# Setup phase of the cross-attention kernel: PSUM bank assignment of the projection groups, and placement and timing of the tanh-gate broadcast

A Trainium2 kernel in raw Bass, reviewed for correctness before it was run.

## The reference

~~~python
import numpy as np
import jax
import jax.numpy as jnp
def _softmax(x, axis=-1):
    return jax.nn.softmax(x, axis=axis)
def _gelu(x):
    return jax.nn.gelu(x, approximate=True)
def _silu(x):
    return jax.nn.silu(x)
def _sigmoid(x):
    return jax.nn.sigmoid(x)
def _layernorm(x, axis=-1, eps=1e-05):
    m = jnp.mean(x, axis=axis, keepdims=True)
    v = jnp.var(x, axis=axis, keepdims=True)
    return (x - m) / jnp.sqrt(v + eps)
def _scatter_add(tgt, idx, src, axis=0):
    return tgt.at[idx].add(src)
def _segment_sum(src, seg, n):
    return jax.ops.segment_sum(src, seg, n)
kernel_name = 'mk_flamingo_gated_d1_seqx_r4_1cbab5'
def setup_inputs(seed: int=0):
    np.random.seed(seed)
    _w = jnp.asarray
    def _rec_inputs():
        import jax
        import jax.numpy as jnp
        _rk = jax.random.key(seed)
        x = -0.0002928 + 1 * jax.random.normal(jax.random.fold_in(_rk, 1), (2, 1024, 256), jnp.float32)
        _lenS = 1024 - jax.random.randint(jax.random.fold_in(_rk, 7), (2,), 0, max(1, 1024 // 4) + 1, jnp.int32)
        _lenS2 = 64 - jax.random.randint(jax.random.fold_in(_rk, 8), (2,), 0, max(1, 64 // 4) + 1, jnp.int32)
        _ctx_1024P = jax.random.normal(jax.random.fold_in(_rk, 11), (2, 16, 256), jnp.float32)
        _ctx_1024c = jax.random.dirichlet(jax.random.fold_in(_rk, 511), 0.3 * jnp.ones((16,), jnp.float32), (2, 64))
        _ctx_1024t = jnp.einsum('bsk,bkd->bsd', _ctx_1024c, _ctx_1024P)
        _ctx_1024t = _ctx_1024t * jax.lax.rsqrt(jnp.mean(jnp.square(_ctx_1024t)) + 1e-12) * 0.953939
        ctx_1024 = -1.39393e-06 + 0.999914 * (_ctx_1024t + 0.3 * jax.random.normal(jax.random.fold_in(_rk, 611), (2, 64, 256), jnp.float32))
        _g = jax.random.normal(jax.random.fold_in(_rk, 9001), (2, 1), jnp.float32)
        _g = jnp.sign(_g) * jnp.maximum(jnp.abs(_g), 1.0) + (_g == 0) * 1.0
        g_xattn = _g[0]
        g_ffn = _g[1]
        return (x, ctx_1024, g_xattn, g_ffn)
    x, ctx_1024, g_xattn, g_ffn = _rec_inputs()
    def _L0_xattn_setup():
        import jax, jax.numpy as jnp
        import numpy as np
        B, N, D_MODEL, H, DH = (2, 512, 256, 16, 64)
        SCALE = DH ** (-0.5)
        key = jax.random.key(seed)
        ks = jax.random.split(key, 6)
        def lin(k, fan_in, shape):
            return jax.random.normal(k, shape, dtype=jnp.float32) / np.sqrt(fan_in)
        return {'x': jax.random.normal(ks[0], (B, N, D_MODEL), dtype=jnp.float32), 'context': jax.random.normal(ks[1], (B, N, D_MODEL), dtype=jnp.float32), 'Wq': lin(ks[2], D_MODEL, (D_MODEL, H * DH)), 'Wk': lin(ks[3], D_MODEL, (D_MODEL, H * DH)), 'Wv': lin(ks[4], D_MODEL, (D_MODEL, H * DH)), 'Wo': lin(ks[5], H * DH, (H * DH, D_MODEL)), 'bo': jnp.zeros((D_MODEL,), dtype=jnp.float32)}
    _L0_xattn_all = _L0_xattn_setup()
    _L0_xattn_in = {k: v for k, v in _L0_xattn_all.items() if k in ('Wq', 'Wk', 'Wv', 'Wo', 'bo')}
    del _L0_xattn_all
    def _L0_ffn_setup():
        import jax, jax.numpy as jnp
        import numpy as np
        B, T, H = (8, 512, 256)
        F = 1024
        E = 8
        TOP_K = 2
        key = jax.random.key(seed)
        ks = jax.random.split(key, 6)
        s_h = 1.0 / np.sqrt(H)
        s_f = 1.0 / np.sqrt(F)
        return {'hidden_states': jax.random.normal(ks[0], (B, T, H), dtype=jnp.float32), 'gate_w': jax.random.uniform(ks[1], (H, E), minval=-s_h, maxval=s_h, dtype=jnp.float32), 'w1': jax.random.uniform(ks[2], (E, H, F), minval=-s_h, maxval=s_h, dtype=jnp.float32), 'b1': jax.random.uniform(ks[3], (E, F), minval=-s_h, maxval=s_h, dtype=jnp.float32), 'w2': jax.random.uniform(ks[4], (E, F, H), minval=-s_f, maxval=s_f, dtype=jnp.float32), 'b2': jax.random.uniform(ks[5], (E, H), minval=-s_f, maxval=s_f, dtype=jnp.float32)}
    _L0_ffn_all = _L0_ffn_setup()
    _L0_ffn_in = {k: v for k, v in _L0_ffn_all.items() if k in ('gate_w', 'w1', 'b1', 'w2', 'b2')}
    del _L0_ffn_all
    return {'x': x, 'ctx_1024': ctx_1024, 'g_xattn': g_xattn, 'g_ffn': g_ffn, 'L0_xattn_Wq': _L0_xattn_in['Wq'], 'L0_xattn_Wk': _L0_xattn_in['Wk'], 'L0_xattn_Wv': _L0_xattn_in['Wv'], 'L0_xattn_Wo': _L0_xattn_in['Wo'], 'L0_xattn_bo': _L0_xattn_in['bo'], 'L0_ffn_gate_w': _L0_ffn_in['gate_w'], 'L0_ffn_w1': _L0_ffn_in['w1'], 'L0_ffn_b1': _L0_ffn_in['b1'], 'L0_ffn_w2': _L0_ffn_in['w2'], 'L0_ffn_b2': _L0_ffn_in['b2']}
def reference(x, ctx_1024, g_xattn, g_ffn, L0_xattn_Wq, L0_xattn_Wk, L0_xattn_Wv, L0_xattn_Wo, L0_xattn_bo, L0_ffn_gate_w, L0_ffn_w1, L0_ffn_b1, L0_ffn_w2, L0_ffn_b2):
    import jax
    import jax.numpy as jnp
    def _L0_xattn_ref(x, context, Wq, Wk, Wv, Wo, bo):
        import jax, jax.numpy as jnp
        import numpy as np
        B, N, D_MODEL, H, DH = (2, 512, 256, 16, 64)
        SCALE = DH ** (-0.5)
        b, n, _ = x.shape
        m = context.shape[1]
        q = (x @ Wq).reshape(b, n, H, DH)
        k = (context @ Wk * SCALE).reshape(b, m, H, DH)
        v = (context @ Wv).reshape(b, m, H, DH)
        scores = jnp.einsum('bihd,bjhd->bhij', q, k)
        attn = jax.nn.softmax(scores, axis=-1)
        out = jnp.einsum('bhij,bjhd->bihd', attn, v)
        out = out.reshape(b, n, H * DH)
        return out @ Wo + bo
    def _L0_ffn_ref(hidden_states, gate_w, w1, b1, w2, b2):
        import jax, jax.numpy as jnp
        import numpy as np
        B, T, H = (8, 512, 256)
        F = 1024
        E = 8
        TOP_K = 2
        b, t, h = hidden_states.shape
        seq_rep = hidden_states.mean(axis=1)
        router_logits = seq_rep @ gate_w
        probs = jax.nn.softmax(router_logits.astype(jnp.float32), axis=-1)
        top_w, top_i = jax.lax.top_k(probs, TOP_K)
        top_w = top_w / top_w.sum(axis=-1, keepdims=True)
        top_w = top_w.astype(hidden_states.dtype)
        combine = jnp.zeros((b, E), dtype=hidden_states.dtype)
        combine = combine.at[jnp.arange(b)[:, None], top_i].set(top_w)
        out = jnp.zeros_like(hidden_states)
        for e in range(E):
            hmid = jax.nn.gelu(jnp.einsum('bth,hf->btf', hidden_states, w1[e]) + b1[e], approximate=False)
            y = jnp.einsum('btf,fh->bth', hmid, w2[e]) + b2[e]
            out = out + combine[:, e][:, None, None] * y
        return out
    x = x + jnp.tanh(g_xattn[0]) * _L0_xattn_ref(_layernorm(x, axis=-1), ctx_1024, L0_xattn_Wq, L0_xattn_Wk, L0_xattn_Wv, L0_xattn_Wo, L0_xattn_bo)
    x = x + jnp.tanh(g_ffn[0]) * _L0_ffn_ref(_layernorm(x, axis=-1), L0_ffn_gate_w, L0_ffn_w1, L0_ffn_b1, L0_ffn_w2, L0_ffn_b2)
    return x
_drawn_inputs = setup_inputs
def setup_inputs(seed=0):
    import zlib
    import numpy as np
    out = dict(_drawn_inputs(seed))
    spreads = {'L0_xattn_bo': (0.0, 0.1)}
    factors = {'L0_ffn_b1': 7.112, 'L0_ffn_b2': 5.272}
    for name, (base, spread) in spreads.items():
        noise = np.random.default_rng([zlib.crc32(name.encode()), seed]).standard_normal(out[name].shape)
        drawn = base * np.exp(spread * noise) if base else spread * noise
        out[name] = jnp.asarray(drawn.astype(out[name].dtype))
    for name, factor in factors.items():
        out[name] = (out[name] * factor).astype(out[name].dtype)
    return out
~~~

## The kernel before

This version passed the check below.

Parts that the change does not touch are left out, as marked.

~~~python
import concourse.bass as bass
from concourse import mybir
from contextlib import ExitStack
def gated_cross_attention_moe_kernel(nc, x, xT, ctx_tokens, g_xattn, g_ffn, Wq, Wk, Wv, Wo, bo,
                                     gate_w, w1, b1, w2, b2, out):
    f32 = mybir.dt.float32
    f32r = mybir.dt.float32r
    u32 = mybir.dt.uint32
    i32 = mybir.dt.int32
    ALU = mybir.AluOpType
    ACT = mybir.ActivationFunctionType
    AX = mybir.AxisListType.X
    ds = bass.ds
    P = 128
    B, M, D = ctx_tokens.shape
    S = out.shape[0] // B
    HD = 2 * Wv.shape[-1]
    DH = 64
    H = HD // DH
    E, _, F = w1.shape
    TOP = 2
    NT = B * S // P
    TB = S // P
    KD = D // P
    NP = HD // P
    NF = F // P
    HM = H * M
    CH = 512
    NCH = S // CH
    BANK = 512
    NQ = B * TOP
    SCALE = DH ** -0.5
    EPS = 1e-5
    LEAD, LAG = 2, 3
# ... lines 35 to 65 left out
    gg = place("gg", [1, 2])
    tg_row = place("tg_row", [1, 2])
    tg = place("tg", [P, 2])
    mx = place("mx", [P, 2, H])
    sm = place("sm", [P, 2, H])
# ... lines 71 to 85 left out
    b2m = place("b2m", [P, KD, E])
    ones_row = place("ones_row", [1, P])
    iota = place("iota", [P, E])
    b1sel = place("b1sel", [P, B, TOP, NF])
# ... lines 90 to 154 left out
    with stack:
        ps = stack.enter_context(nc.psum_tensor("ps", [P, 8, BANK], f32))
        def sem(name):
            return stack.enter_context(nc.semaphore(name))
# ... lines 159 to 169 left out
        bias_done = sem("bias_done")
        tanh_done, tg_spread, tg_ready = sem("tanh_done"), sem("tg_spread"), sem("tg_ready")
        grp_done, grp_act, grp_dve = sem("grp_done"), sem("grp_act"), sem("grp_dve")
        grp_hi = sem("grp_hi")
# ... lines 174 to 186 left out
        stat_out, stat_in, xT_raw, xT_ready = (sem(n) for n in ("stat_out", "stat_in", "xT_raw", "xT_ready"))
        y_rstd, x_rstd, xn_by_dve, w1_first = sem("y_rstd"), sem("x_rstd"), sem("xn_by_dve"), sem("w1_first")
        staged_w1 = [sem("staged_w1_0"), sem("staged_w1_1")]
        staged_half = [sem("staged_half_0"), sem("staged_half_1")]
        staged_w2 = [sem("staged_w2_0"), sem("staged_w2_1")]
        w_hi_done, w_lo_done = sem("w_hi_done"), sem("w_lo_done")
        h_done, gelu_done, hhi_ready, hlo_ready, w2_done = (
            sem(n) for n in ("h_done", "gelu_done", "hhi_ready", "hlo_ready", "w2_done"))
        FREE_BANKS, FREE_GELS, FREE_SPLITS = 2, 4, 4
        PIECES0 = 4
        Y_AT = {5: 8, 6: 9, 7: 10, 8: 15}
        Y_BETWEEN = {4: 11, 5: 12, 6: 13, 7: 14}
        MEANS_AT, PICK_AT, SHARES_AT = 8, 10, 11
        LOGITS = [2, 7]
        EARLY = {NT: (0, 1), NT + 1: (2,)}
        EARLY_BANK = [2, 3, 7]
        OWN_BANK = 5
        def behind(q, c):
            return 4 if q == 0 and c == 0 else 2
        def staged(q):
            return 16 * (q // TOP + q % TOP)
        BETWEEN = range(4, NF)
        PIECES_ACT = [0, 0, 0, 0, 2, 1, 1, 1] + [0, 0, 0, 1] + [0, 0, 2, 2, 2, 2, 2, 0]
        PIECES_DVE = [0, 0, 0, 0, 0, 0, 0, 0] + [0, 1, 2, 2] + [0, 1, 1, 1, 2, 2, 2, 2]
        assert sum(PIECES_ACT) == sum(PIECES_DVE) == NCH * NF
        def place_of(c, f, between=False):
            return f if c == 0 and not between else f + NF - BETWEEN[0] if between else NF + len(BETWEEN) + f
        def pieces(table, q, c, f, between=False):
            if q + 1 == NQ:
                return []
            if q > 0:
                return [(c, f)]
            n = place_of(c, f, between)
            return [(i // NF, i % NF) for i in range(sum(table[:n]), sum(table[:n + 1]))]
        T_END = NT - CH // P
        TILE_BANK = [2, 3, 6, 7]
        B2_MIX_AT, B2_ROW_AT, B2_BANK = 6, 7, 7
        def by_tokens(q, c):
            return q >= TOP and c == NCH - 1
        FINISH_AT = (1, 1)
        def back_pair(q, c, f):
            return {(TOP, 0, 1): 0, (TOP, 0, 2): 1, (TOP, 0, 3): 2, (TOP, 0, 4): 3,
                    (NQ - 1, 1, 3): 4, (NQ - 1, 1, 4): 5}.get((q, c, f))
        def back_bank(pair):
            return 6 + pair % 2 if pair < TB // 2 else pair - TB // 2
        def sum_is_through(eng, b, c):
            eng.wait_ge(w2_done, ((b * TOP + TOP - 1) * NCH + c + 1) * NF + FREE_SPLITS)
            if b > 0:
                eng.wait_ge(oTT_done, (b - 1) * (TB // 2) + (c + 1) * (TB // 2 // NCH))
        def over_chunks(eng, q, body):
            if q != 1:
                for c in range(NCH):
                    body(c)
            else:
                with eng.Fori(0, NCH) as c:
                    body(c)
        oT0_ready, oT1_ready, oTT_done, x2_done, stored = (
            sem(n) for n in ("oT0_ready", "oT1_ready", "oTT_done", "x2_done", "stored"))
        A0, V0 = [("A", i) for i in range(8)], [("vT", 0), ("vT", 1)] + [("VW", i) for i in range(4)]
        LATE = {5: ("VW", 4), 7: ("VW", 6)}
        late_groups = [(kind, i + odd) for kind, i in LATE.values() for odd in range(2)]
        setup_groups = [("ctxT", 0), ("kT", 0), ("kT", 1)]
        groups = setup_groups + A0 + V0 + late_groups
        number = {g: n for n, g in enumerate(groups)}
        GRP_BANK = dict(zip(groups, [0, 1, 2, 3, 4, 5, 6, 0, 1, 3, 4, 2, 6, 4, 5, 0, 6] + [0, 1] * len(LATE)))
        assert all(s % 2 == 1 for s in LATE)
        GRP_BEFORE = {g: next((h for h in reversed(groups[:n]) if GRP_BANK[h] == GRP_BANK[g]), None)
                      for n, g in enumerate(groups)}
        ACT_READS = [("kT", 0), ("kT", 1), ("vT", 0)]
        reader = {}
        counts = {"act": 0, "dve": 0}
        for kind, i in groups:
            who = "act" if (kind, i) in ACT_READS else "dve"
            counts[who] += 1
            reader[(kind, i)] = (who, counts[who])
        HI_AT = {g: n + 1 for n, g in enumerate(g for g in groups if g[0] in ("A", "VW"))}
        def a_part(w, i):
            half, ct, odd = i // 4, i // 2 % 2, i % 2
            return w[:, ct, :].rearrange("p (b u m x) -> p u m b x", b=B, u=4, x=M)[:, 2 * half + odd, :, :, :]
        def wait_group_read(eng, kind, i):
            who, n = reader[(kind, i)]
            eng.wait_ge(grp_act if who == "act" else grp_dve, n)
        STEPS = list(range(-LEAD, NT + LAG))
        Y_WITH_X = {8: 0, 9: 1, 10: 2, 11: 3, 12: 4, 13: 6}
        Y_AFTER = {12: 5, 13: 7}
        Y_FIRST, Y_WHILE = 7, {8: 1, 9: 2, 10: 3}
        ROUTE0 = 14
        Y_PARTS = [(0, 4), (4, 8), (8, 12), (12, 16)]
        X_PARTS = [(0, TB // 2), (TB // 2, TB), (TB, NT)]
        X_BY_DVE = X_PARTS[1][0]
        SPREAD_PARTS = [(XT0, TB), (TB, NT)]
        x_stat = [nc.dram_tensor(f"x_stat_{i}", (2, P, t1 - t0), f32, kind="Internal").ap()
                  for i, (t0, t1) in enumerate(SPREAD_PARTS)]
        def x_raw(t):
            return xs[0][:, t - XT0, :, :] if t < XT1 else xs[1][:, t - XT1, :, :]
        def run_steps(step):
            for s in STEPS:
                step(s, s % 2)
        def active(t):
            return 0 <= t < NT
        def wait_pos(eng, s, v):
            if v > 0:
                eng.wait_ge(s, v)
        block = stack.enter_context(nc.Block())
        @block.sync
        def _(sp):
            def load_x(i, b, t0, t1):
                sp.dma_start(xt[:, b * TB + t0:b * TB + t1, :], x_block(b, t0, t1)).then_inc(ld_x[i], 16)
            sp.dma_start(ctx_sb[:, :], ctx_tokens.rearrange("b m d -> (b m) d")).then_inc(ld_ctx, 16)
            load_x(0, 0, 0, 2)
            sp.dma_start(wk_sb[:, :, HD // 2:HD], Wk[1].rearrange("k p n -> p k n")).then_inc(ld_wk[1], 16)
            load_x(1, 0, 2, TB // 2)
            for half in range(2):
                blocks = slice(half * NP // 2, (half + 1) * NP // 2)
                sp.dma_start(wqT[:, blocks, :], Wq[half]).then_inc(ld_wq[half], 16)
            for half in range(2):
                cols = slice(half * HD // 2, (half + 1) * HD // 2)
                sp.dma_start(wv_sb[:, :, cols], Wv[half].rearrange("k p n -> p k n")).then_inc(ld_wv[half], 16)
            load_x(2, 0, TB // 2, TB)
            sp.dma_start(wo_sb[:, :, :], Wo.rearrange("(k p) n -> p k n", p=P)).then_inc(ld_wo, 16)
            sp.dma_start(bo_rows[:, :], bo.rearrange("(o n) -> o n", o=1).broadcast_to([M, D])).then_inc(ld_bo, 16)
            load_x(3, 1, 0, TB)
            sp.wait_ge(grp_done, number[("kT", 1)] + 1)
            sp.dma_start(xs[0][:, :, :, :], xT[0:P * (XT1 - XT0) * D].rearrange("(p t k i) -> p t k i", p=P, k=KD, i=P)).then_inc(xT_raw, 16)
            sp.dma_start(xs[1][:, :, :, :], xT[P * (XT1 - XT0) * D:P * (NT - XT0) * D].rearrange("(p t k i) -> p t k i", p=P, k=KD, i=P)).then_inc(xT_raw, 16)
            sp.dma_start(gate_sb[:, :, :], gate_w.rearrange("(k p) e -> p k e", p=P)).then_inc(ld_gate, 16)
            sp.dma_start(b1T[:, :, :], b1.rearrange("e (f p) -> p e f", p=P), allow_slow_non_contiguous=True).then_inc(ld_b12, 16)
            sp.dma_start(b2T[:, :, :], b2.rearrange("e (k p) -> p e k", p=P), allow_slow_non_contiguous=True).then_inc(ld_b12, 16)
            sp.dma_start(b2_rows[:, :], b2[:, :]).then_inc(ld_b2, 16)
            sp.wait_ge(grp_done, number[("vT", 1)] + 1)
            for i, (t0, t1) in enumerate(SPREAD_PARTS):
# ... lines 318 to 321 left out
                sp.dma_start(spread[i][:, :, :, :].rearrange("p r i t -> p (r i t)"),
                             x_stat[i].rearrange("(o r) i t -> o (r i t)", o=1).broadcast_to([P, 2 * P * (t1 - t0)])).then_inc(stat_in, 16)
            sp.wait_ge(grp_done, len(groups))
            for q in range(NQ):
                b, slot = q // TOP, q % TOP
# ... lines 327 to 352 left out
        def _(pool):
            nc.gpsimd.memset(ident[:, :], 0.0).then_inc(zeros_ready, 1)
            pool.wait_ge(zeros_ready, 1)
            nc.gpsimd.affine_select(out=ident[:, :], in_=ident[:, :], compare_op=ALU.not_equal, fill=1.0,
                                    base=0, pattern=[[-1, P]], channel_multiplier=1).then_inc(ident_ready, 1)
            nc.gpsimd.memset(ones_row[:, :], 1.0).then_inc(rows_ready, 1)
            for e in range(E):
                last = nc.gpsimd.memset(iota[:, e:e + 1], float(e))
# ... lines 361 to 378 left out
            def y_head(i):
                newton_head(*Y_PARTS[i], ve_y, len(X_PARTS) + i + 1)
            def y_rstds(i, times):
                newton(*Y_PARTS[i], rstd2, times)
# ... lines 383 to 434 left out
            for t in range(TB, NT):
                if t == Y_PARTS[3][0]:
                    pool.wait_ge(guess_ready, len(X_PARTS) + 4)
                pool.wait_ge(yT_done, t - 1)
                nc.gpsimd.tensor_tensor(yb[:, t % 2, :], xt[:, t, :], mean2[:, t:t + 1].broadcast_to([P, D]),
# ... lines 440 to 444 left out
        def _(act):
# ... lines 446 to 468 left out
            act.wait_ge(rows_ready, 1)
            nc.scalar.activation(warm[:, 0:1], ones_row[:, 0:1], ACT.Exp)
            act.wait_ge(ld_g, 32)
            nc.scalar.activation(tg_row[:, :], gg[:, :], ACT.Tanh).then_inc(tanh_done, 1)
            def group(kind, i):
                n = number[(kind, i)]
                bank = ps[:, GRP_BANK[(kind, i)], :]
                if kind in ("kT", "vT"):
                    act.wait_ge(grp_done, n + 1)
# ... lines 478 to 484 left out
                if kind == "VW":
                    if i % 4 == 0:
                        act.wait_ge(bias_done, i // 4 + 1)
                    else:
                        act.wait_ge(grp_done, n + 1)
                    act.wait_ge(tg_ready, 1)
                    nc.scalar.activation(vw[:, 2 * i:2 * i + 2, 0:D], bank.rearrange("p (m n) -> p m n", m=2),
                                         ACT.Copy, scale=tg[:, 0:1]).then_inc(grp_hi, 1)
            def x_high(t):
                if t < XT0:
# ... lines 495 to 523 left out
            def step(s, par):
# ... lines 525 to 551 left out
                if s == NT:
                    w1_high(1)
                    nc.scalar.activation(warm[:, 1:2], ones_row[:, 0:1], ACT.Gelu)
                if s == NT + 1:
                    w2_high(0)
                if s in LATE:
                    for odd in range(2):
                        group(LATE[s][0], LATE[s][1] + odd)
                if active(s) and s != 1:
                    heads(s)
# ... lines 562 to 582 left out
            for q in range(NQ):
# ... lines 584 to 589 left out
                def chunk(c):
# ... lines 591 to 607 left out
                    if q == 0 and c == 0:
                        for f in BETWEEN:
                            if f in Y_BETWEEN:
                                y_high_1(Y_BETWEEN[f])
                            for pc, pf in pieces(PIECES_ACT, q, c, f, True):
                                weights_high(q, pc, pf)
                over_chunks(act, q, chunk)
        @block.vector
        def _(dve):
# ... lines 617 to 628 left out
                    tt(d, me, mo, ALU.subtract)
                    tt(m, me, mo, ALU.add)
                    link(tt(v, ce, co, ALU.add))
                    ts(m, m, 0.5, None, ALU.mult)
                    tt(d, d, d, ALU.mult)
                    link(ts(v, v, 1.0 / D, EPS, ALU.mult, ALU.add))
                    link(stt(v, d, 0.25, v, ALU.mult, ALU.add))
                    link(ts(r.bitcast(i32), v.bitcast(i32), -0.5, float(0x5F3759DF), ALU.mult, ALU.add))
                for part in (1, 2, 3):
                    if part in parts:
                        link(stt(u, v, -0.5, r, ALU.mult, ALU.mult))
                        link(tt(u, u, r, ALU.mult))
                        link(stt(r, u, 1.5, r, ALU.add, ALU.mult))
            stats_at = [0]
            stats_of = {}
            def x_stats(i, tiles):
                dve.wait_ge(ld_x[i], 16)
                for t in tiles:
                    nc.vector.bn_stats(stats1[:, t, :], xt[:, t, :]).then_inc(stats_done, 1)
                    stats_at[0] += 1
                    stats_of[t] = stats_at[0]
            def x_norm(i):
                t0, t1 = X_PARTS[i]
                dve.wait_ge(stats_done, stats_of[t1 - 1])
                norm(t0, t1, mean1, rstd1, ve_x, range(4) if i == 0 else (0,))
                dve.sem_inc(guess_ready, 1)
            def group(kind, i):
                n = number[(kind, i)]
                bank = ps[:, GRP_BANK[(kind, i)], :]
                if kind == "ctxT":
                    dve.wait_ge(grp_done, n + 1)
                    nc.vector.tensor_copy(ctxT[:, :, :], bank[:, 0:D].rearrange("p (k i) -> p k i", k=KD)).then_inc(grp_dve, 1)
                if kind == "vT":
                    dve.wait_ge(grp_done, n + 1)
                    nc.vector.tensor_copy(vT_sb[:, 4 * i:4 * i + 4, :, :].rearrange("p m b j -> p (m b j)"),
                                          bank).then_inc(grp_dve, 1)
                if kind == "A":
                    dve.wait_ge(grp_hi, HI_AT[(kind, i)])
                    nc.vector.tensor_tensor(a_part(a_lo, i), bank.rearrange("p (m b x) -> p m b x", m=4, b=B),
                                            as_f32(a_part(a_hi, i)), ALU.subtract).then_inc(grp_dve, 1)
                if kind == "VW":
                    dve.wait_ge(tg_ready, 1)
                    dve.wait_ge(grp_hi, HI_AT[(kind, i)])
                    nc.vector.scalar_tensor_tensor(vw[:, 2 * i:2 * i + 2, D:2 * D],
                                                   bank.rearrange("p (m n) -> p m n", m=2), tg[:, 0:1],
                                                   as_f32(vw[:, 2 * i:2 * i + 2, 0:D]), ALU.mult,
                                                   ALU.subtract).then_inc(grp_dve, 1)
            def out_bias(b):
                dve.wait_ge(ld_bo, 16)
                dve.wait_ge(grp_done, number[("VW", 4 * b)] + 1)
                head0 = ps[0:M, GRP_BANK[("VW", 4 * b)], 0:D]
                nc.vector.tensor_tensor(head0, head0, bo_rows[:, :], ALU.add).then_inc(bias_done, 1)
            def x_low(t):
                q = t % 2
                src = ps[:, 7, 0:D].rearrange("p (k i) -> p k i", k=KD)
                dve.wait_ge(xhi_ready, t + 1)
                nc.vector.tensor_tensor(xT_lo[:, q, :, :], src, as_f32(xT_hi[:, q, :, :]),
                                        ALU.subtract).then_inc(xlo_ready, 1)
            nc.vector.memset(warm_w[:, :], 0.0).then_inc(warm_ready, 1)
            dve.sem_inc(hlo_ready, FREE_GELS)
            group("ctxT", 0)
            x_stats(0, range(0, 2))
            x_stats(1, range(2, TB // 2))
            x_norm(0)
            dve.wait_ge(tg_spread, 1)
            nc.vector.tensor_copy(tg[:, :], ps[:, 7, 0:2]).then_inc(tg_ready, 1)
            for g in A0[:6]:
                group(*g)
            x_low(0)
            for g in A0[6:]:
                group(*g)
            x_low(1)
            x_stats(2, range(TB // 2, TB))
            def step(s, par):
                if active(s - LAG):
                    residual(s - LAG)
                    if s != NT + 1:
                        residual_stats(s - LAG)
                if s in (6, 10):
                    y_guess((s - 6) // 4)
                if s in Y_WHILE:
                    y_tile(Y_WHILE[s])
                if s == ROUTE0:
                    route_pick(0)
                t = s - 2
                if active(t):
                    for half in range(2):
                        dve.wait_ge(phi_ready, 2 * t + half + 1)
                        nc.vector.tensor_tensor(pT_lo[:, par, 4 * half:4 * half + 4, :],
                                                ps[:, 4 + half, :].rearrange("p (m i) -> p m i", m=4),
                                                as_f32(pT_hi[:, par, 4 * half:4 * half + 4, :]),
                                                ALU.subtract).then_inc(plo_ready, 1)
                if s == NT + 1:
                    residual_stats(s - LAG)
                t = s - 1
                if active(t):
                    q = (par - 1) % 2
                    dve.wait_ge(exp_done, t + 1)
                    nc.vector.tensor_reduce(sm[:, q, 0:H // 2], sx[:, q, 0:BANK].rearrange("p (h m) -> p h m", m=M),
                                            AX, ALU.add).then_inc(sum_done, 1)
                    dve.wait_ge(sum_done, t + 1)
                    dve.wait_ge(head_done, t + 1)
                    wait_pos(dve, mul_done, 2 * (t - 1))
                    nc.vector.reciprocal(rs[:, q, :], sm[:, q, :]).then_inc(recip_done, 1)
                if s + LEAD == X_BY_DVE:
                    x = s + LEAD
                    dve.wait_ge(x_rstd, 1)
                    dve.wait_ge(xT_done, x - 1)
                    nc.vector.tensor_scalar(xn[:, par, :], xt[:, x, :], mean1[:, x:x + 1], rstd1[:, x:x + 1],
                                            ALU.subtract, ALU.mult).then_inc(xn_by_dve, 1)
                if s == 1:
                    for g in V0[2:5]:
                        group(*g)
                t = s + 1
                if active(t) and t >= 2:
                    q = (par + 1) % 2
                    dve.wait_ge(xhi_ready, t + 1)
                    src = ps[:, 7, 0:D].rearrange("p (k i) -> p k i", k=KD) if t < XT0 else x_raw(t)
                    nc.vector.tensor_tensor(xT_lo[:, q, :, :], src, as_f32(xT_hi[:, q, :, :]),
                                            ALU.subtract).then_inc(xlo_ready, 1)
                if s in Y_WITH_X:
                    y_low(Y_WITH_X[s], 7, D, Y_WITH_X[s] + 1)
                t = s
                if active(t):
                    dve.wait_ge(scores_done, t + 1)
                    sc = ps[:, 2 * par:2 * par + 2, :].rearrange("p a (h m) -> p (a h) m", m=M)
                    nc.vector.tensor_reduce(mx[:, par, :], sc, AX, ALU.max, negate=True).then_inc(max_done, 1)
                    if LATE.get(s) == ("VW", 4):
                        out_bias(1)
                t = s
                if active(t):
                    dve.wait_ge(max_done, t + 1)
                    wait_pos(dve, pT_done, 2 * (t - 1))
                    nc.vector.tensor_tensor(sx[:, par, 0:BANK].rearrange("p (h m) -> p h m", m=M),
                                            sc[:, 0:H // 2, :],
                                            mx[:, par, 0:H // 2].unsqueeze(2).broadcast_to([P, H // 2, M]),
# ... lines 765 to 773 left out
                if s == Y_FIRST:
                    y_tile(0)
                if s in LATE:
                    for odd in range(2):
                        group(LATE[s][0], LATE[s][1] + odd)
                if s in (2, 3):
                    x_stats(3, range(TB + 4 * (s - 2), TB + 4 * (s - 2) + 4))
# ... lines 781 to 835 left out
            def route_shares(b):
# ... lines 837 to 842 left out
                nc.vector.tensor_tensor(b1m[:, :, :, :], b1T[:, :, :].rearrange("p e f -> p f e").unsqueeze(1).broadcast_to([P, TOP, NF, E]),
                                        hot[:, :, :].unsqueeze(2).broadcast_to([P, TOP, NF, E]), ALU.mult)
                link(nc.vector.tensor_scalar(sw, share[:, :], tg[:, 1:2], None, ALU.mult))
                nc.vector.tensor_reduce(b1sel[:, b, :, :], b1m[:, :, :, :], AX, ALU.add)
                nc.vector.tensor_scalar(mix[:, 0, :], hot[:, 0, :], sw[:, 0:1], None, ALU.mult)
# ... lines 848 to 920 left out
            for q in range(NQ):
# ... lines 922 to 925 left out
                def chunk(c):
# ... lines 927 to 944 left out
                    if q == 0 and c == 0:
                        for f in BETWEEN:
                            if f in Y_BETWEEN:
                                y_low_1(Y_BETWEEN[f])
                            for pc, pf in pieces(PIECES_DVE, q, c, f, True):
                                weights_low(q, pc, pf)
                over_chunks(dve, q, chunk)
# ... lines 952 to 958 left out
        def _(pe):
            mm = nc.tensor.matmul
            pe.wait_ge(warm_ready, 1)
            def warm_up(n):
                for _ in range(n):
                    mm(ps[:, 7, 0:P], warm_w[:, :], warm_w[:, :], start=True, stop=True)
            def three(acc, hi_w, lo_w, hi_x, lo_x, start, stop):
                mm(acc, hi_w, hi_x, start=start, stop=False)
                mm(acc, hi_w, lo_x, start=False, stop=False)
                return mm(acc, lo_w, hi_x, start=False, stop=stop)
            def group(kind, i):
                bank = ps[:, GRP_BANK[(kind, i)], :]
                if GRP_BEFORE[(kind, i)]:
                    wait_group_read(pe, *GRP_BEFORE[(kind, i)])
                if kind == "ctxT":
                    pe.wait_ge(ident_ready, 1)
                    pe.wait_ge(ld_ctx, 16)
                    for k in range(KD):
                        last = nc.tensor.transpose(bank[:, k * P:(k + 1) * P], ctx_sb[:, k * P:(k + 1) * P], ident[:, :])
                if kind in ("kT", "vT"):
                    w_sb = wk_sb if kind == "kT" else wv_sb
                    pe.wait_ge(ld_wk[i] if kind == "kT" else ld_wv[i], 16)
                    wait_group_read(pe, "ctxT", 0)
                    for m in range(4):
                        for k in range(KD):
                            c0 = (4 * i + m) * P
                            last = mm(bank[:, m * P:(m + 1) * P], w_sb[:, k, c0:c0 + P], ctxT[:, k, :],
                                      start=(k == 0), stop=(k == KD - 1))
                last.then_inc(grp_done, 1)
            def two_banks(kind, i):
                banks = []
                for odd in range(2):
                    banks.append(ps[:, GRP_BANK[(kind, i + odd)], :])
                    if GRP_BEFORE[(kind, i + odd)]:
                        wait_group_read(pe, *GRP_BEFORE[(kind, i + odd)])
                return banks
            def score_pair(i):
                half, ct = i // 4, i // 2 % 2
                banks = two_banks("A", i)
                wait_group_read(pe, "kT", half)
                pe.wait_ge(ld_wq[half], 16)
                for m in range(4):
                    for odd in range(2):
                        r = slice(odd * DH, (odd + 1) * DH)
                        last = mm(banks[odd][:, m * P:(m + 1) * P], wqT[r, 4 * half + m, ct * P:(ct + 1) * P],
                                  kT_sb[r, 4 * half + m, :, :].rearrange("p b j -> p (b j)"), start=True, stop=True)
                        if m == 3:
                            last.then_inc(grp_done, 1)
            def value_pair(i):
                b, half = i // 4, i // 2 % 2
                banks = two_banks("VW", i)
                pe.wait_ge(ld_wo, 16)
                wait_group_read(pe, "vT", half)
                for c in range(2):
                    for pos in range(2):
                        m = 4 * half + 2 * c + pos
                        for odd in range(2):
                            r = slice(odd * DH, (odd + 1) * DH)
                            last = mm(banks[odd][pos * M:(pos + 1) * M, c * D:(c + 1) * D], vT_sb[r, m, b, :],
                                      wo_sb[r, m, :], start=True, stop=True)
                            if c == 1 and pos == 1:
                                last.then_inc(grp_done, 1)
            warm_up(6)
            group("ctxT", 0)
            warm_up(3)
            group("kT", 0)
            group("kT", 1)
            pe.wait_ge(rows_ready, 1)
            pe.wait_ge(tanh_done, 1)
            mm(ps[:, 7, 0:2], ones_row[:, :], tg_row[:, :], start=True, stop=True).then_inc(tg_spread, 1)
            for i in range(0, 8, 2):
                score_pair(i)
            def step(s, par):
                t = s - 2
                if active(t):
                    if t == 0:
                        wait_group_read(pe, "VW", 1)
                    for half in range(2):
                        pe.wait_ge(mul_done, 2 * t + half + 1)
                        wait_pos(pe, plo_ready, 2 * t + half - 1)
                        for m in range(4):
                            c0 = (4 * half + m) * P
                            last = nc.tensor.transpose(ps[:, 4 + half, m * P:(m + 1) * P],
                                                       sx[:, par, c0:c0 + P], ident[:, :])
                        last.then_inc(pT_done, 1)
                if s in EARLY:
                    pe.wait_ge(sub_done, NT)
                    if s == NT:
                        pe.wait_ge(w1_first, 1)
                    else:
                        pe.wait_ge(w_lo_done, 1)
                    for f in EARLY[s]:
                        if EARLY_BANK[f] == 3:
                            pe.wait_ge(head_done, NT)
                        first_layer(0, 0, f)
                if s == ROUTE0:
                    pe.wait_ge(sub_done, s)
                    route(0)
                t = s + 1
                if s in Y_WITH_X:
                    wait_pos(pe, ylo_ready, len([1 for at in (Y_WITH_X, Y_AFTER) for n in at if n < s]))
                    y_transpose(Y_WITH_X[s], 7, D)
                if active(t) and t < XT0:
                    q = (par + 1) % 2
                    if t == X_BY_DVE:
                        pe.wait_ge(xn_by_dve, 1)
                    else:
                        pe.wait_ge(xn_ready, t + (t < X_BY_DVE))
                    wait_pos(pe, xlo_ready, t)
                    if t == 0:
                        pe.wait_ge(tg_ready, 1)
                    for k in range(KD):
                        last = nc.tensor.transpose(ps[:, 7, k * P:(k + 1) * P], xn[:, q, k * P:(k + 1) * P], ident[:, :])
                    last.then_inc(xT_done, 1)
                if s == -1:
                    group("vT", 0)
                t = s
                if active(t):
                    if t == 1:
                        wait_group_read(pe, "vT", 0)
                        wait_group_read(pe, "vT", 1)
                    if t == 2:
                        wait_group_read(pe, "VW", 2)
                    if s - 1 in LATE:
                        wait_group_read(pe, LATE[s - 1][0], LATE[s - 1][1] + 1)
                    pe.wait_ge(xlo_ready, t + 1)
                    wait_pos(pe, sub_done, t - 1)
                    wait_pos(pe, head_done, t - 1)
                    if t == ROUTE0 + 1:
                        pe.wait_ge(idx_ready, 1)
                    boff = (t // TB) * HM
                    for c in range(2):
                        if t < 2:
                            wait_group_read(pe, "A", 4 * c + 3)
                        for k in range(KD):
                            lo, hi = xT_lo[:, par, k, :], xT_hi[:, par, k, :]
                            wh, wl = (w[:, k, ds(boff + c * BANK, BANK)] for w in (a_hi, a_lo))
                            last = three(ps[:, 2 * par + c, :], hi, lo, wh, wl, k == 0, k == KD - 1)
                    last.then_inc(scores_done, 1)
                if s == 0:
                    group("vT", 1)
                    value_pair(0)
                    pe.wait_ge(sub_done, 1)
                    value_pair(2)
                if s in LATE:
                    pe.wait_ge(sub_done, s)
                    pe.wait_ge(head_done, s)
                    value_pair(LATE[s][1])
                t = s - 2
                if active(t):
                    if t % TB == 0:
                        wait_group_read(pe, "VW", 4 * (t // TB) + 3)
                    wait_pos(pe, x1_done, t - 1)
                    bm = (t // TB) * NP
                    acc = ps[:, 6, par * D:(par + 1) * D]
                    for m in range(NP):
                        if m % 4 == 0:
                            pe.wait_ge(plo_ready, 2 * t + m // 4 + 1)
                        if m == 3 and s in Y_AFTER:
                            pe.wait_ge(ylo_ready, Y_AFTER[s])
                            y_transpose(Y_AFTER[s], 7, D)
                        vh, vl = (vw[:, ds(bm + m, 1), c * D:(c + 1) * D].rearrange("p o n -> p (o n)") for c in range(2))
                        last = three(acc, pT_hi[:, par, m, :], pT_lo[:, par, m, :], vh, vl, m == 0, m == NP - 1)
                    last.then_inc(out_done, 1)
            def y_transpose(t, bank, c0):
                pe.wait_ge(y_ready, t + 1)
                for k in range(KD):
                    last = nc.tensor.transpose(ps[:, bank, c0 + k * P:c0 + (k + 1) * P],
                                               yb[:, t % 2, k * P:(k + 1) * P], ident[:, :])
                last.then_inc(yT_done, 1)
            def route(b):
                pe.wait_ge(rep_ready, b + 1)
                pe.wait_ge(ylo_ready, (b + 1) * TB)
                pe.wait_ge(ld_gate, 16)
                for k in range(KD):
                    last = mm(ps[:, LOGITS[b], D:D + E], repb[:, k, :], gate_sb[:, k, :], start=(k == 0), stop=(k == KD - 1))
                last.then_inc(logits_done, 1)
            def first_layer(q, c, f):
# ... lines 1137 to 1166 left out
            def b2_row(n):
# ... lines 1168 to 1171 left out
                if n == B2_ROW_AT:
                    pe.wait_ge(ld_b2, 16)
                    pe.wait_ge(mixT_ready, 1)
                    mm(ps[:, B2_BANK, D:2 * D], mixT[:, :], b2_rows[:, :], start=True, stop=True).then_inc(b2_done, 1)
            def second_layer(q, c, f):
                slot, n = q % TOP, (c + q * NCH) * NF + f
# ... lines 1178 to 1247 left out
_INS = ["x", "ctx_1024", "g_xattn", "g_ffn", "L0_xattn_Wq", "L0_xattn_Wk", "L0_xattn_Wv", "L0_xattn_Wo",
        "L0_xattn_bo", "L0_ffn_gate_w", "L0_ffn_w1", "L0_ffn_b1", "L0_ffn_w2", "L0_ffn_b2"]
_X_BLOCKS = [(0, 0, 2), (0, 2, 4), (0, 4, 8), (1, 0, 8)]
# ... lines 1251 to 1266 left out
def kernel(**inputs):
# ... lines 1268 to 1273 left out
    for name in _INS:
        a = _laid_out(_np.asarray(inputs[name]), name)
        arrays[f"in_{name}_dram"] = a
        args.append(nc.dram_tensor(f"in_{name}_dram", a.shape, _mybir.dt.from_np(a.dtype), kind="ExternalInput").ap())
    xT = _laid_out(_np.asarray(inputs["x"]), "xT")
    arrays["in_xT_dram"] = xT
    args.insert(1, nc.dram_tensor("in_xT_dram", xT.shape, _mybir.dt.from_np(xT.dtype), kind="ExternalInput").ap())
    shape = inputs["x"].shape
    out = nc.dram_tensor("out_0_dram", (shape[0] * shape[1], shape[2]), _mybir.dt.float32,
# ... lines 1283 to 1287 left out
~~~

## The change

The change shortens the start of the kernel by taking the broadcast of tanh(g) off the Vector engine's early path. The gate pair moves to columns D:D+2 of PSUM bank 7, out of the way of the x transposes in columns 0:D, so the Vector engine can copy it after the eight A groups and PE no longer waits for `tg_ready` before its first transpose. The banks of A6, A7 and vT0 are rotated to 2, 3 and 4, so that each group takes over a bank that is released early.

~~~diff
--- before.py
+++ after.py
@@ -247,9 +247,9 @@
         late_groups = [(kind, i + odd) for kind, i in LATE.values() for odd in range(2)]
         setup_groups = [("ctxT", 0), ("kT", 0), ("kT", 1)]
         groups = setup_groups + A0 + V0 + late_groups
         number = {g: n for n, g in enumerate(groups)}
-        GRP_BANK = dict(zip(groups, [0, 1, 2, 3, 4, 5, 6, 0, 1, 3, 4, 2, 6, 4, 5, 0, 6] + [0, 1] * len(LATE)))
+        GRP_BANK = dict(zip(groups, [0, 1, 2, 3, 4, 5, 6, 0, 1, 2, 3, 4, 6, 4, 5, 0, 6] + [0, 1] * len(LATE)))
         assert all(s % 2 == 1 for s in LATE)
         GRP_BEFORE = {g: next((h for h in reversed(groups[:n]) if GRP_BANK[h] == GRP_BANK[g]), None)
                       for n, g in enumerate(groups)}
         ACT_READS = [("kT", 0), ("kT", 1), ("vT", 0)]
@@ -689,15 +689,15 @@
             group("ctxT", 0)
             x_stats(0, range(0, 2))
             x_stats(1, range(2, TB // 2))
             x_norm(0)
-            dve.wait_ge(tg_spread, 1)
-            nc.vector.tensor_copy(tg[:, :], ps[:, 7, 0:2]).then_inc(tg_ready, 1)
             for g in A0[:6]:
                 group(*g)
             x_low(0)
             for g in A0[6:]:
                 group(*g)
+            dve.wait_ge(tg_spread, 1)
+            nc.vector.tensor_copy(tg[:, :], ps[:, 7, D:D + 2]).then_inc(tg_ready, 1)
             x_low(1)
             x_stats(2, range(TB // 2, TB))
             def step(s, par):
                 if active(s - LAG):
@@ -1024,9 +1024,9 @@
             group("kT", 0)
             group("kT", 1)
             pe.wait_ge(rows_ready, 1)
             pe.wait_ge(tanh_done, 1)
-            mm(ps[:, 7, 0:2], ones_row[:, :], tg_row[:, :], start=True, stop=True).then_inc(tg_spread, 1)
+            mm(ps[:, 7, D:D + 2], ones_row[:, :], tg_row[:, :], start=True, stop=True).then_inc(tg_spread, 1)
             for i in range(0, 8, 2):
                 score_pair(i)
             def step(s, par):
                 t = s - 2
@@ -1064,10 +1064,8 @@
                         pe.wait_ge(xn_by_dve, 1)
                     else:
                         pe.wait_ge(xn_ready, t + (t < X_BY_DVE))
                     wait_pos(pe, xlo_ready, t)
-                    if t == 0:
-                        pe.wait_ge(tg_ready, 1)
                     for k in range(KD):
                         last = nc.tensor.transpose(ps[:, 7, k * P:(k + 1) * P], xn[:, q, k * P:(k + 1) * P], ident[:, :])
                     last.then_inc(xT_done, 1)
                 if s == -1:
~~~

## The check

The check is the build for the chip, then a run in the instruction-level simulator with its race detector on. The run must end, and the outputs must be finite and agree with the reference within bounds. The ways it can end:

A. it passes
B. a data race: two accesses to the same memory (SBUF, PSUM or DRAM) that nothing orders, a PSUM bank conflict among them
C. a semaphore race: a wait that different increments can meet, or an increment or clear that is not ordered with a wait and can change what the wait sees
D. deadlock or hang: instructions wait on each other for ever, whether the build finds the cycle, the simulator stops, or the run times out
E. NaN or inf turns up in an output or on the way
F. wrong values: finite, but they differ from the reference by more than the check allows
G. a read of memory that was never written or still holds another tile's data, or an access out of bounds
H. the build refuses the kernel: no space, an operand or instruction that the hardware rules do not allow, or a check of the builder such as low-precision accumulation
I. the chip stops the program with an error

## The review, before the run

Sizes: D=256, B=2, S=1024, so TB=8, NT=16 and X_BY_DVE=4.

**Bank rotation.** The list now gives A6→2, A7→3, vT0→4, with VW0 still in 4.
- `GRP_BEFORE` is derived from the list. A6 waits for kT1's ACT read, A7 for A0's DVE read, vT0 for A1's DVE read, and VW0 for vT0's ACT read. Each of these reads comes earlier in its engine's order, so no cycle appears.
- Scores of tile 0 write banks 0 and 1, which held A4 and A5. `pe.wait_ge(xlo_ready, t + 1)` covers them, because `x_low(0)` follows A0..A5 on DVE.
- Scores of tile 1 write banks 2 and 3, now A6 and A7. PE already waited for A7's read at tile 0 with c=1, and DVE reads A6 before A7. Safe.
- pT of tile 0 writes banks 4 and 5 behind `wait_group_read(pe, "VW", 1)`. Safe.
- The order of groups is unchanged, so the `grp_done`, `grp_hi`, `grp_act` and `grp_dve` counts keep their meaning.

**Gate value.** The matmul writes `ps[:, 7, D:D + 2]`. The x transposes write only columns 0:256, and the y transposes into D:2D come many steps later. A later start flag in the bank clears written-bits, not data, and the A and kT groups already rely on that. The copied value is correct.

**tg_ready.** There is one increment. The visible ACT and DVE consumers are the VW groups, which come after A7 on both engines, and the copy needs only `tg_spread` and A7. No deadlock, and no ambiguous wait.

**Bank 7, the place that deserves the least trust.** For the copy in its new place behind A7, the removed `pe.wait_ge(tg_ready, 1)` was the only visible edge from DVE's gate copy to PE's next write of bank 7. The order now is:
- DVE: A0..A5, `x_low(0)` (raises `xlo_ready` to 1), A6, A7, wait `tg_spread`, copy from bank 7, `x_low(1)`.
- PE: gate matmul, the score pairs, transpose of tile 0 into bank 7, vT0, transpose of tile 1 into bank 7.

The tile 0 transpose is ordered before the copy, through `xT_done`, `xhi_ready` and `x_low(0)`. The tile 2 transpose waits for `xlo_ready` 2, so it follows the copy.

The tile 1 transpose waits only for `xn_ready` 2 and `xlo_ready` 1. DVE gives that `xlo_ready` before A6, A7 and the copy. The vT0 group in between asks only for `ctxT`, `ld_wv[0]` and A1's read, none of which waits for the copy. Nothing visible makes PE wait for the copy.

In the other direction, the copy waits for the gate matmul and for ACT's A6 and A7 highs. Those do not imply that the tile 1 transpose is done, unless ACT runs `x_high(1)` before A7. DVE's own order A6, A7, `x_low(1)` suggests that ACT does not.

So a PE write of bank 7 columns 0:256 and a DVE read of columns 256:258, on the same 128 partitions, are unordered. ACT's `x_high(1)` read of that bank may also coincide with the copy.

Disjoint columns do not help. The Trainium skill's "PSUM — Partial Sum Buffer" page says that two engines on one bank and quadrant collide whichever columns they touch, and that guarding must go by bank. Elsewhere the visible code is ordered by bank: the halves of bank 6 are serialised because `plo_ready` of tile t follows `residual(t-1)` on DVE. The moved copy breaks that pattern.

By rough timing the transposes may finish while DVE is still on A6 and A7. But vT0 stands in front of them and waits for the Wv load, so the two can also meet. A checker that goes by ordering reports the pair either way.

**Other.** Shapes, dtypes and arithmetic are unchanged. `tg` is [P,2] and the source is [P,2]. No uninitialised read was found.

Chances: A 31%, B 60%, C 2%, D 2%, E 0.5%, F 1.5%, G 1.5%, H 1%, I 0.5%.

Forecast: B.

## The result

The version failed with a data race.

~~~text
PsumBankConflict: PSUM bank conflict (core 0): PE WRITE(ps) and the earlier DVE READ(ps) both use PSUM bank 7, partitions 0-31, and nothing orders them: the earlier instruction is DVE instruction #33 and engine PE is only synchronized with DVE instructions through #30. Two engines may not access one 2048-byte PSUM bank within the same 32-partition quadrant at the same time, reads included and whether or not their bytes overlap (here partitions 0-127 on DVE and 0-127 on PE): the bank is one single-ported RAM per partition and the hardware does not arbitrate. On trn2 the NEFF runs to completion and NRT reports TRAINIUM_NC_ERROR_TYPE_PSUM_COLLISION (NRT_EXEC_COMPLETED_WITH_ERR, code 1004), a colliding read can return corrupted data and a colliding Activation or DVE write is mostly dropped; measured for every pairing of a PE write, an Activation read or write and a DVE read or write in one block, clean across quadrants and across banks. Order the two with a semaphore wait, or put them on different banks. (neuron-cc's scheduler fences such pairs, in a pass concourse does not run; Tile serializes the accesses to each PSUM bank.)
Prior Instruction I-1492 : DVE TensorCopy wait:S[tg_spread]>=1 out=[dt.float32@tg_65_set:[[2, 128], [1, 2]]] in=[dt.float32@ps_set+3840:[[4096, 128], [1, 2]]]  update:S[tg_ready]++1
Current Instruction I-2914 :  PE Matmult wait:S[xlo_ready]>=1 out=[dt.float32@ps_set+3584:[[4096, 128], [1, 128]]] in=[dt.float32@ident_50_set:[[128, 128], [1, 128]], dt.float32@xn_122_set+256:[[512, 128], [1, 128]]] start_tensor_calc=True stop_tensor_calc=True is_transpose=True tile_size=(128, 128) tile_position=(0, 0) 
~~~

## The repair

A later version passed the same check. Against the failing version:

~~~diff
--- before.py
+++ after.py
@@ -684,25 +684,26 @@
                 dve.wait_ge(xhi_ready, t + 1)
                 nc.vector.tensor_tensor(xT_lo[:, q, :, :], src, as_f32(xT_hi[:, q, :, :]),
                                         ALU.subtract).then_inc(xlo_ready, 1)
             nc.vector.memset(warm_w[:, :], 0.0).then_inc(warm_ready, 1)
             dve.sem_inc(hlo_ready, FREE_GELS)
             group("ctxT", 0)
             x_stats(0, range(0, 2))
             x_stats(1, range(2, TB // 2))
             x_norm(0)
-            for g in A0[:6]:
+            group(*A0[0])
+            dve.wait_ge(tg_spread, 1)
+            nc.vector.tensor_copy(tg[:, :], ps[:, 7, 0:2]).then_inc(tg_ready, 1)
+            for g in A0[1:6]:
                 group(*g)
             x_low(0)
             for g in A0[6:]:
                 group(*g)
-            dve.wait_ge(tg_spread, 1)
-            nc.vector.tensor_copy(tg[:, :], ps[:, 7, D:D + 2]).then_inc(tg_ready, 1)
             x_low(1)
             x_stats(2, range(TB // 2, TB))
             def step(s, par):
                 if active(s - LAG):
                     residual(s - LAG)
                     if s != NT + 1:
                         residual_stats(s - LAG)
                 if s in (6, 10):
                     y_guess((s - 6) // 4)
@@ -1019,19 +1020,19 @@
                             if c == 1 and pos == 1:
                                 last.then_inc(grp_done, 1)
             warm_up(6)
             group("ctxT", 0)
             warm_up(3)
             group("kT", 0)
             group("kT", 1)
             pe.wait_ge(rows_ready, 1)
             pe.wait_ge(tanh_done, 1)
-            mm(ps[:, 7, D:D + 2], ones_row[:, :], tg_row[:, :], start=True, stop=True).then_inc(tg_spread, 1)
+            mm(ps[:, 7, 0:2], ones_row[:, :], tg_row[:, :], start=True, stop=True).then_inc(tg_spread, 1)
             for i in range(0, 8, 2):
                 score_pair(i)
             def step(s, par):
                 t = s - 2
                 if active(t):
                     if t == 0:
                         wait_group_read(pe, "VW", 1)
                     for half in range(2):
                         pe.wait_ge(mul_done, 2 * t + half + 1)
@@ -1059,18 +1060,20 @@
                     wait_pos(pe, ylo_ready, len([1 for at in (Y_WITH_X, Y_AFTER) for n in at if n < s]))
                     y_transpose(Y_WITH_X[s], 7, D)
                 if active(t) and t < XT0:
                     q = (par + 1) % 2
                     if t == X_BY_DVE:
                         pe.wait_ge(xn_by_dve, 1)
                     else:
                         pe.wait_ge(xn_ready, t + (t < X_BY_DVE))
                     wait_pos(pe, xlo_ready, t)
+                    if t == 0:
+                        pe.wait_ge(tg_ready, 1)
                     for k in range(KD):
                         last = nc.tensor.transpose(ps[:, 7, k * P:(k + 1) * P], xn[:, q, k * P:(k + 1) * P], ident[:, :])
                     last.then_inc(xT_done, 1)
                 if s == -1:
                     group("vT", 0)
                 t = s
                 if active(t):
                     if t == 1:
                         wait_group_read(pe, "vT", 0)
~~~

## Which parts matter

Each of these was run through the same check:

- only the part of the repair at lines 698 to 699 (from `dve.wait_ge(tg_spread, 1)`) of the failing version: deadlocked ("DeadlockException: Deadlock detected! / simulate(): machine quiescent with 14 timeline(s) still parked — deadlock: /   core 0 I-1527: parked on SemWait { wait: SyncWait { sync_type: semaphore, id: 131, ant_name: Some("tg_ready"), wait_mode: sem_ge_imm, wait_value: Some(1), wait_reg: None }, receive_overhead_ns: 11 }")
- only the part of the repair at lines 1068 to 1068 (from `for k in range(KD):`) of the failing version: deadlocked ("DeadlockException: Deadlock detected! / simulate(): machine quiescent with 45 timeline(s) still parked — deadlock: /   core 0 I-1486: parked on SemWait { wait: SyncWait { sync_type: semaphore, id: 143, ant_name: Some("xhi_ready"), wait_mode: sem_ge_imm, wait_value: Some(1), wait_reg: None }, receive_overhead_ns: 7 }")
- the repair without its part at lines 693 to 693 (from `for g in A0[:6]:`) of the failing version: deadlocked ("DeadlockException: Deadlock detected! / simulate(): machine quiescent with 44 timeline(s) still parked — deadlock: /   core 0 I-1486: parked on SemWait { wait: SyncWait { sync_type: semaphore, id: 143, ant_name: Some("xhi_ready"), wait_mode: sem_ge_imm, wait_value: Some(1), wait_reg: None }, receive_overhead_ns: 7 }")
- the repair without its part at lines 1028 to 1028 (from `mm(ps[:, 7, D:D + 2], ones_row[:, :], tg_row[:, :], start=True, stop=T`) of the failing version: gave wrong values ("output 0 (2, 1024, 256): relative error 4.355e-01 (under 2e-2 is asked for); farthest at (1, 260, 16): -0.6005553007125854 for -2.736196517944336")
- only the part of the repair at lines 693 to 693 (from `for g in A0[:6]:`) of the failing version: failed with a data race, as before
- only the part of the repair at lines 1028 to 1028 (from `mm(ps[:, 7, D:D + 2], ones_row[:, :], tg_row[:, :], start=True, stop=T`) of the failing version: failed with a data race, as before

## Why

**The fault.** Two lines together cause it. One is the late gate copy, `nc.vector.tensor_copy(tg[:, :], ps[:, 7, D:D + 2])`, now placed after A6 and A7 on DVE. The other is the removal of `pe.wait_ge(tg_ready, 1)` at `t == 0` on PE. No edge is left from the copy to PE's next write of bank 7 after tile 0.

The message can be counted out.
- A bank holds 512 columns, so `ps_set+3840` is 7*512 + 256: bank 7, column D. That is the copy.
- `ps_set+3584` is bank 7, column 0.
- `xn_122_set+256` with a row of 512 is slot 1, k=0, so t is odd. `xlo_ready>=1` comes from `wait_pos(pe, xlo_ready, t)`, so t is 1. The PE instruction is the first transpose of tile 1.
- DVE order is `x_low(0)`, A6, A7, copy. With one instruction each, the copy being #33 makes `x_low(0)` #30, exactly how far PE is synchronised.

`x_low(0)` raises `xlo_ready` to 1 three instructions before the copy. The vT0 group that PE runs in between waits only on A1's read, ctxT's read and a load. PE may therefore write bank 7 while DVE reads it. Columns 256:258 and 0:128 do not overlap, but the message says overlap of bytes does not matter.

**The repair.** It puts the copy right after A0, before `x_low(0)`. It restores `pe.wait_ge(tg_ready, 1)` before tile 0's transposes, deletes the late copy and returns the matmul to columns 0:2. After the gate matmul, PE then cannot write bank 7 again until the copy is done. This is a real semaphore order, not a silenced report.

What the runs of parts decide:
- **Line 1068 alone (the wait).** On DVE, `x_low(0)` stands before the late copy. On PE, the new wait stands before tile 0's transposes. DVE parks on `xhi_ready` 1, which by the order of the pipeline needs those transposes. PE waits for `tg_ready`, which comes from the copy behind `x_low(0)`. That is a cycle, so the copy has to move as well.
- **Line 693 alone (the early copy).** It still races: the late copy remains, and PE waits for neither copy. By reading, the early copy is then unordered with tile 0's transposes as well.
- **Lines 698 to 699 alone.** The deletion leaves no increment of `tg_ready` at all, so its waiters park for ever.
- **All but line 693.** Again no copy is left. On PE, the wait stands before tile 0's transposes and nothing can meet it. On DVE, `x_low(0)` parks on `xhi_ready`.
- **Line 1028 alone (the columns).** It still races, so the columns are not the cure.
- **All but line 1028.** The matmul writes D:D+2 while the copy reads 0:2, giving wrong values. Columns 0:2 last held the product of the zeroed `warm_w`, so a zero gate is the likely reading. The part is needed only so that writer and reader agree.

The `GRP_BANK` rotation is absent from the repair and stays in the passing version, so it is not a race by itself. By reading, none of the waits that it changes would have ordered the copy before tile 1's transposes.

**Not settled.** The repair without line 1068, and without lines 698 to 699, were not run. By reading, both are needed. Without the wait, PE knows DVE only through A0's read (by A7's bank) when tile 0 writes bank 7, and now over the gate's own columns. With the late copy kept, the race stays.

Keeping D:D+2 in both matmul and early copy should also do (not run). So might keeping the late copy and waiting for `tg_ready` at `t == 1` (not run). The latter depends on ACT's order, which is in lines left out.

## On a chip

Yes, whenever the transpose and the copy meet in time, which nothing in the code prevents. The Trainium skill's "PSUM — Partial Sum Buffer" page says such a run completes with status 1004 and that colliding reads mostly return wrong data; here that data would be the gate `tg`, which scales the value products and the expert shares. If the copy meets no other engine's access to the bank (ACT's `x_high(1)` read may be another), the copied value is intact.

## The review in hindsight

The review named the fault and the letter. The deciding step was going through the bank 7 writers tile by tile: tile 0 is ordered before the copy, tile 2 after it, and "The tile 1 transpose waits only for `xn_ready` 2 and `xlo_ready` 1", with that `xlo_ready` given before A6, A7 and the copy. The tool names exactly this pair. The review also closed the tempting excuse of disjoint columns by going by bank, and cleared the bank rotation, which the repair bears out.

One hedged side remark was not borne out by the simulator's order. "By rough timing the transposes may finish while DVE is still on A6 and A7" points the other way from the report, where the copy is the earlier access. The forecast of B did not rest on it: the review added that the two can also meet, and that a checker that goes by ordering reports the pair either way.

The review called the removed wait the only visible edge but did not ask whether putting it back would be enough. The code already showed that it would not: the copy stands behind `x_low(0)`, which needs tile 0's transposes. The run of that part alone deadlocked.

## What to carry to other kernels

When a wait is removed, list every later access to the same PSUM bank by another engine and name the edge that orders each one, trip by trip; disjoint columns do not count as order. An increment given by an instruction ahead of the read does not cover the read. When an instruction is moved within its engine's queue, putting its old wait back unchanged may no longer work: here the wait alone turned the race into a deadlock, because the copy had moved behind work that needs the waiter.
